# A change to a kernel

A Trainium2 kernel in raw Bass. Each change is traced through the code before it is run; then its result is given, and at the end why.

## The inputs

The reference program's inputs, by name, type and shape:

~~~text
x: float32 [16, 256, 256]
ctx_1024: float32 [16, 256, 256]
L0_xattn_igate_kernel: float32 [768, 8]
L0_xattn_igate_bias: float32 [8]
L0_xattn_fgate_kernel: float32 [768, 8]
L0_xattn_fgate_bias: float32 [8]
L0_xattn_outnorm_weight: float32 [8, 32]
L0_ffn_w12: float32 [8, 1024, 256]
L0_ffn_w3: float32 [8, 256, 512]
L0_ffn_gate_w: float32 [8, 256]
~~~

## The kernel

This version passes the check below. Parts that the changes do not touch are left out, as marked.

~~~python
from contextlib import ExitStack
import numpy as np
import concourse.bass as bass
from concourse import mybir
ALU = mybir.AluOpType
ACT = mybir.ActivationFunctionType
AX = mybir.AxisListType
F32 = mybir.dt.float32
F32R = mybir.dt.float32r
BF16 = mybir.dt.bfloat16
I32 = mybir.dt.int32
U32 = mybir.dt.uint32
P = 128
B, S, E = 16, 256, 256
NH, DH = 8, 32
NE, HID = 8, 512
TOPK = 2
NC = S // P
NK = E // P
HG = P // DH
NG = NH // HG
DV = DH + 1
N = B * S
NT = N // P
TILES = (N * TOPK + NE * (P - 1)) // P
ROWS = N + P
ROW = E + NE
KH = HID // P
NX = 4
KS = float(DH) ** -0.5
LN_EPS, HEAD_EPS, NORM_EPS = 1e-5, 1e-6, 1e-6
PARTS = 3
MASKED = -1e30
def wait(eng, sem, value):
    if isinstance(value, int) and value <= 0:
        return
    eng.wait_ge(sem, value)
class Steps:
    def __init__(self, eng, sem, base):
        self.eng, self.sem, self.base, self.n = eng, sem, base, 0
    def then(self, ins):
        ins.then_inc(self.sem, 1)
        self.n += 1
        self.eng.wait_ge(self.sem, self.base + self.n)
def build(nc, x, ctx, ctxv, ctxT, gkq, gkk, gkv, ibias, fbias, onw, w12T, w3T, gateT, ident, identb,
          maskT, trib, marks, iota, out):
    qT_dram = nc.dram_tensor("qT_scratch", (B, P, NG, S), F32).ap()
    gate_dram = nc.dram_tensor("gate_scratch", (B, 2 * NH, S), F32).ap()
    negM_dram = nc.dram_tensor("negM_scratch", (PARTS, B * NH, S), BF16).ap()
    g_dram = nc.dram_tensor("g_scratch", (B, PARTS, NH, S), BF16).ap()
    table = nc.dram_tensor("token_table", (ROWS, ROW), F32).ap()
# ... lines 52 to 57 left out
    with ExitStack() as stack:
        def sb(name, shape, dt=F32, on=None):
            return (on or stack).enter_context(nc.sbuf_tensor(name, shape, dt))
        def sem(name):
            return stack.enter_context(nc.semaphore(name))
        bank = [stack.enter_context(nc.psum_tensor(f"bank{i}", [P, 512], F32)) for i in range(8)]
        w12h = sb("w12h", [P, NE, NK, 2 * HID], F32R)
        w12l = sb("w12l", [P, NE, NK, 2 * HID], F32R)
        id_f = sb("id_f", [P, P])
# ... lines 67 to 69 left out
        gate_w = sb("gate_w", [P, NK, NE])
        scores = sb("scores", [P, NT, NE])
# ... lines 72 to 76 left out
        onwb = sb("onwb", [P, NH, DH], on=early)
# ... lines 78 to 100 left out
        X = [sb(f"x3_{i}", [P, NC, NH, DH], on=m) for i in range(2)]
        KT = [sb(f"kt{i}", [P, NG, S], on=m) for i in range(2)]
        QBD = [sb(f"qbd{i}", [P, NG, HG, S], on=m) for i in range(2)]
        QTB = [sb(f"qtb{i}", [P, NG, P], on=m) for i in range(2)]
        LG = [sb(f"lg{i}", [PARTS * (NH + 1), S], BF16, on=m) for i in range(2)]
        RM = [sb(f"rm{i}", [PARTS * (NH + 1), NH, S], BF16, on=m) for i in range(2)]
        KN = [sb(f"kn{i}", [P, E], on=m) for i in range(2)]
        AUG = [sb(f"aug{i}", [P, NC, NH, DV], on=m) for i in range(2)]
        VW = [sb(f"vw{i}", [P, NH, DV], on=m) for i in range(2)]
        D = [sb(f"d{i}", [P, HG * P], on=m) for i in range(2)]
        C = [sb(f"c{i}", [P, HG * P], on=m) for i in range(2)]
        KVB = [sb(f"kvb{i}", [P, NG, HG, DV], on=m) for i in range(2)]
        TOT = [sb(f"tot{i}", [P, NC * NH, DV], on=m) for i in range(2)]
        X2N = [sb(f"x2n{i}", [P, NC, E], on=m) for i in range(2)]
        X2T = sb("x2t", [P, NC, NK, P], on=m)
        wabs, wmax, wden, rec, mu, var, z, z2, lnz, zp, sc = (
            sb(n, [P, NC * NH], on=m)
            for n in ("wabs", "wmax", "wden", "rec", "mu", "var", "z_", "z2_", "lnz", "zp", "sc"))
        st3 = sb("st3", [P, NC, 6], on=m)
        mv3 = sb("mv3", [P, NC, 2], on=m)
        lnv3 = sb("lnv3", [P, NC], on=m)
        rs3 = sb("rs3", [P, NC], on=m)
# ... lines 123 to 127 left out
        SCN = NT * NE
        def rt(name, w, dt=F32):
            return sb(name, [P, w], dt, on=r)
# ... lines 131 to 139 left out
        OHP = [rt(f"ohp{i}", P, BF16) for i in range(2)]
        OHJ = [rt(f"ohj{i}", 2 * TILES, BF16) for i in range(2)]
# ... lines 142 to 144 left out
        XG = [sb(f"xg{i}", [P, ROW], on=f) for i in range(NX)]
        XH = [sb(f"xh{i}", [P, NK, P], F32R, on=f) for i in range(2)]
        XL = [sb(f"xl{i}", [P, NK, P], F32R, on=f) for i in range(2)]
        SG = [sb(f"sg{i}", [P, HID], on=f) for i in range(2)]
        HD = [sb(f"hd{i}", [P, HID], on=f) for i in range(2)]
        HT = [sb(f"ht{i}", [P, KH, P], on=f) for i in range(2)]
        YS = [sb(f"ys{i}", [P, E], on=f) for i in range(2)]
        PC = [sb(f"pc{i}", [P, 1], on=f) for i in range(NX)]
        IXG = [sb(f"ixg{i}", [P, 1], U32, on=f) for i in range(NX)]
        IXS = [sb(f"ixs{i}", [P, 1], U32, on=f) for i in range(2)]
        f.close()
        def sems(*names):
            return tuple(sem(n) for n in names)
        def two(name):
            return [sem(f"{name}_{i}") for i in range(2)]
        consts_in, zero_rows, zero_out = sems("consts_in", "zero_rows", "zero_out")
        dve_carrier, pool_carrier = sems("dve_carrier", "pool_carrier")
# ... lines 162 to 168 left out
            "pair_in", "pair_dve", "pair_act", "parts_ready", "parts_out")
        abs_ready, log_ready, g_ready, dcol_ready, cols_psum, cols_ready = sems(
            "abs_ready", "log_ready", "g_ready", "dcol_ready", "cols_psum", "cols_ready")
        wst_in = two("wst_in")
        w_hi, w_lo = sems("w_hi", "w_lo")
        in3, inx, x_out, row_out = two("in3"), two("inx"), two("x_out"), two("row_out")
        zeroed, marks_in = sems("zeroed", "marks_in")
        e_ready, d_ready, s_ready, c_ready = sems("e_ready", "d_ready", "s_ready", "c_ready")
        vw_ready, kv_psum, kvb_ready, pv_group, inter_ready = sems(
            "vw_ready", "kv_psum", "kvb_ready", "pv_group", "inter_ready")
        o0_taken, o1_taken, post_steps, cen_ready, sq_ready = sems(
            "o0_taken", "o1_taken", "post_steps", "cen_ready", "sq_ready")
        z_ready, z_log, zpow_ready, y_ready, mix_steps, x2_ready = sems(
            "z_ready", "z_log", "zpow_ready", "y_ready", "mix_steps", "x2_ready")
        late_steps, var3_log, rstd3, x2n_ready = sems("late_steps", "var3_log", "rstd3", "x2n_ready")
        x2t_psum, x2t_ready, score_psum, score_ready = sems(
            "x2t_psum", "x2t_ready", "score_psum", "score_ready")
        w3_in, r_steps, r_diff, r_exp, r_ones, r_counts, probs_ready, probs_out = sems(
            "w3_in", "r_steps", "r_diff", "r_exp", "r_ones", "r_counts", "probs_ready", "probs_out")
        onehots, inverted, tables = sems("onehots", "inverted", "tables")
# ... lines 189 to 194 left out
        def gating(eng, step):
            for b in range(4):
                step(b, b)
            with eng.Fori(1, B // 4) as it:
                for x in range(4):
                    step(it * 4 + x, x)
            for b in range(B, B + 2):
                step(b, b % 4)
        def mixing(eng, step):
            for b in range(4):
                step(b, b % 2)
            with eng.Fori(2, B // 2) as it:
                step(it * 2, 0)
                step(it * 2 + 1, 1)
            for b in range(B, B + 3):
                step(b, b % 2)
        def has(b, back):
            return not isinstance(b, int) or 0 <= b - back < B
        def expert_tiles(eng, step):
            for j in range(NX):
                step(j, j)
            with eng.Fori(1, TILES // NX) as it:
                for x in range(NX):
                    step(it * NX + x, x)
            for x in range(NX):
                step(TILES // NX * NX + x, x)
        def stages(j):
            if not isinstance(j, int):
                return True, True, True
            return j < TILES, j + 1 < TILES, j >= 1
        N_CONST = 12
# ... lines 226 to 229 left out
        def _(sp):
            for dst, src in ((gq, gkq), (gk, gkk), (gv, gkv), (gate_w, gateT)):
                sp.dma_start(dst[:], src.rearrange("p (k g) -> p k g", k=NK)).then_inc(consts_in, 16)
            for dst, src in ((ib, ibias), (fb, fbias), (id_f, ident), (id_b, identb), (mask4, maskT), (io, iota)):
                sp.dma_start(dst[:], src).then_inc(consts_in, 16)
            sp.dma_start(tri[:], trib.rearrange("p (a q) -> p a q", a=2)).then_inc(consts_in, 16)
            sp.dma_start(onwb[:], onw.rearrange("p (h d) -> p h d", h=NH)).then_inc(consts_in, 16)
            def load_w(piece, i):
                wait(sp, w_lo, piece - 1)
                sp.dma_start(wst[i][:], w12T[:, bass.ds(piece * HID, HID)]).then_inc(wst_in[i], 16)
            def load1(b, x):
                if has(b, 0):
                    wait(sp, q_ready, b - 3)
                    sp.dma_start(X1[x][:], x_t[b]).then_inc(x1_in[x], 16)
                    wait(sp, gates_psum, b - 3)
                    sp.dma_start(CT1[x][:], ctxT_t[b]).then_inc(ct1_in[x], 16)
                    load_w(b, x % 2)
# ... lines 247 to 262 left out
            sp.wait_ge(cols_ready, 1)
            sp.wait_ge(zeroed, 1)
            for i in range(2):
                sp.dma_start(LG[i][0:PARTS, :], marks[0:PARTS, 0:S]).then_inc(marks_in, 16)
                sp.dma_start(RM[i][PARTS:PARTS * (NH + 1), :, :],
                             marks[PARTS:PARTS * (NH + 1), :].rearrange("q (h s) -> q h s", h=NH)
                             ).then_inc(marks_in, 16)
            def store(b, i):
                sp.wait_ge(x2n_ready, b + 1)
                sp.dma_start(out_t[b], X[i][:].rearrange("p c h d -> p c (h d)")).then_inc(x_out[i], 16)
                sp.dma_start(table_t[b], X2N[i][:]).then_inc(row_out[i], 16)
            def step(b, i):
                o = 1 - i
                if has(b, 0):
                    wait(sp, inter_ready, b - 1)
                    sp.dma_start(KT[i][:], ctxT_t[b]).then_inc(in3[i], 16)
                    sp.dma_start(AUG[i][:].rearrange("p c h d -> p c (h d)"), ctxv_t[b]).then_inc(in3[i], 16)
                    sp.dma_start(KN[i][:], ctx_t[b, :, 0, :]).then_inc(in3[i], 16)
                    for j in range(HG):
                        sp.dma_start(QBD[i][j * DH:(j + 1) * DH, :, j, :],
                                     qT_dram[b, j * DH:(j + 1) * DH]).then_inc(in3[i], 16)
                    sp.dma_start(QTB[i][:], qT_dram[b, :, :, P:S]).then_inc(in3[i], 16)
                    sp.dma_start(LG[i][PARTS:, :], g_dram[b].rearrange("q h s -> (q h) s")).then_inc(in3[i], 16)
                    sp.dma_start(RM[i][0:PARTS, :, :],
                                 negM_dram[:, bass.ds(b * NH, NH), :]).then_inc(in3[i], 16)
                if has(b, 3):
                    store(b - 3, o)
                if has(b, 1):
                    wait(sp, x_out[o], 8 * (b - 1 - o))
                    sp.dma_start(X[o][:].rearrange("p c h d -> p c (h d)"), x_t[b - 1]).then_inc(inx[o], 16)
                if has(b, 0):
                    load_w(b + B, i)
            mixing(sp, step)
            for i in range(2):
                sp.wait_ge(x_out[i], 16 * (B // 2))
                sp.wait_ge(row_out[i], 16 * (B // 2))
            sp.wait_ge(score_ready, B)
            for e in range(NE):
                sp.dma_start(w3[:, e], w3T[:, e * KH * E:(e + 1) * KH * E].rearrange(
# ... lines 302 to 308 left out
        def _(act):
            def power(out_, log_, in_, column, counter, n, ready):
                nc.scalar.activation(log_, in_, ACT.Ln, bias=eps[:, column:column + 1]).then_inc(counter, 1)
                act.wait_ge(counter, n)
                nc.scalar.activation(out_, log_, ACT.Exp, scale=-0.5).then_inc(ready, 1)
            def high(piece, i, count):
                act.wait_ge(wst_in[i], count)
                nc.scalar.copy(w12h[:].rearrange("p e k h -> p (e k h)")[:, bass.ds(piece * HID, HID)],
                               wst[i][:]).then_inc(w_hi, 1)
            def stage1(b, x):
# ... lines 319 to 322 left out
                if has(b, 1):
# ... lines 324 to 326 left out
                    wait(act, qT_out[o], 8 * (a_ - o))
                    nc.scalar.copy(QT1[o][:].rearrange("p k s -> p (k s)"), bank[o][:]).then_inc(qT_ready, 1)
                    act.wait_ge(qT_ready, a_ + 1)
                    act.dma_start(qT_dram[a_], QT1[o][:]).then_inc(qT_out[o], 16)
                if has(b, 2):
                    a_ = b - 2
                    act.wait_ge(gates_psum, a_ + 1)
                    wait(act, gate_out[i], 8 * (a_ - i))
                    nc.scalar.copy(GS1[i][:], bank[2 + i][0:2 * NH, 0:S]).then_inc(gates_ready, 1)
                    act.wait_ge(gates_ready, a_ + 1)
                    act.dma_start(gate_dram[a_], GS1[i][:]).then_inc(gate_out[i], 16)
# ... lines 338 to 353 left out
            def step(b, i):
                o = 1 - i
                if has(b, 1):
                    act.wait_ge(pv_group, 2 * NG * (b - 1) + NG)
                    wait(act, x2_ready, b - 2)
                    nc.scalar.copy(TOT[o][:, 0:NH, :].rearrange("p h d -> p (h d)"),
                                   bank[4][:, 0:NH * DV]).then_inc(o0_taken, 1)
                def weights(n):
                    if has(b, 0):
                        k = b * 2 * NG + n
                        act.wait_ge(e_ready, k + 1)
                        wait(act, c_ready, k - 1)
                        nc.scalar.activation(D[n % 2][:], bank[n % 2][:], ACT.Exp).then_inc(d_ready, 1)
                weights(0)
                weights(1)
                if has(b, 0):
                    act.wait_ge(kv_psum, b + 1)
                    wait(act, inter_ready, b - 1)
                    for j in range(HG):
                        lo, hi = j * DH, (j + 1) * DH
                        kv = bank[6][lo:hi, 0:NG * HG * DV].rearrange("p (n j d) -> p n j d", n=NG, j=HG)
                        nc.scalar.mul(KVB[i][lo:hi, :, j, :], kv[:, :, j, :], KS).then_inc(kvb_ready, 1)
                if has(b, 2):
                    act.wait_ge(late_steps, 2 * NC * (b - 1))
                    power(rs3[:], lnv3[:], mv3[:, :, 1], 0, var3_log, b - 1, rstd3)
                weights(2)
                weights(3)
                if has(b, 1):
                    act.wait_ge(cen_ready, b)
                    wait(act, row_out[o], 8 * (b - 1 - o))
                    wait(act, x2t_psum, b - 2)
                    nc.scalar.activation(X2N[o][:].rearrange("p c (h d) -> p (c h) d", h=NH),
                                         TOT[o][:, :, 0:DH], ACT.Square).then_inc(sq_ready, 1)
                if has(b, 2):
                    act.wait_ge(x2t_psum, b - 1)
                    wait(act, score_psum, b - 2)
                    for c in range(NC):
                        nc.scalar.copy(X2T[:, c].rearrange("p k s -> p (k s)"),
                                       bank[6 + c][:, 0:E]).then_inc(x2t_ready, 1)
                if has(b, 1):
                    act.wait_ge(z_ready, b)
                    power(zp[:], lnz[:], z2[:], 1, z_log, b, zpow_ready)
                if has(b, 0):
                    high(b + B, i, 8 * (b - i) + 16 + 16 * (B // 2))
            mixing(act, step)
            act.wait_ge(r_diff, 1)
            nc.scalar.activation(ex[:], first[:], ACT.Exp).then_inc(r_exp, 1)
            def expert(j, x):
                i, o = x % 2, 1 - x % 2
                up, ahead, down = stages(j)
                if down:
                    act.wait_ge(ht_psum, j)
                    wait(act, y_psum, j - 2)
                    nc.scalar.copy(HT[o][:].rearrange("p k s -> p (k s)"), bank[5][:]).then_inc(ht_ready, 1)
                if up:
                    act.wait_ge(up_ready, 2 * j + 1)
                    wait(act, hd_ready, j - 1)
                    nc.scalar.activation(SG[i][:], bank[2 * i][:], ACT.Silu).then_inc(sg_ready, 1)
                if ahead:
                    act.wait_ge(xt_psum, j + 2)
                    wait(act, up_ready, 2 * j)
                    nc.scalar.copy(XH[o][:].rearrange("p k s -> p (k s)"), bank[4][:, 0:E]).then_inc(xh_ready, 1)
                if ahead:
                    weigh(j + 1, (x + 1) % NX)
            def weigh(j, x):
                act.wait_ge(xg_in[x], (16 // NX) * (j - x) + 16)
                wait(act, ys_ready, j - NX + 1)
                e = act.value_load(etab[0:1, bass.ds(j, 1)], min_val=0, max_val=NE - 1)
                nc.scalar.copy(PC[x][:], XG[x][:, bass.ds(e + E, 1)]).then_inc(pc_ready, 1)
            act.wait_ge(tables, 1)
            act.wait_ge(xt_psum, 1)
            nc.scalar.copy(XH[0][:].rearrange("p k s -> p (k s)"), bank[4][:, 0:E]).then_inc(xh_ready, 1)
            weigh(0, 0)
            expert_tiles(act, expert)
        @block.vector
        def _(dve):
# ... lines 430 to 434 left out
            v.memset(eps[:, 1:2], HEAD_EPS).then_inc(eps_set, 1)
            v.tensor_tensor(gc[:], gk[:], gv[:], ALU.add).then_inc(gc_ready, 1)
            def stage1(b, x):
                if has(b, 0):
# ... lines 439 to 464 left out
            st.then(v.tensor_scalar(negM[:], M[:], -1.0, None, ALU.mult))
            v.tensor_tensor(mx[:], cs[:], M[:], ALU.add).then_inc(g_ready, 1)
            for k, src in enumerate((negM, g)):
                for q in range(PARTS):
# ... lines 469 to 478 left out
                dve.wait_ge(qT_out[i], 16 * (B // 2))
            dve.wait_ge(zero_out, 32)
            for i in range(2):
                v.memset(QBD[i][:], 0.0)
                ins = v.memset(KVB[i][:], 0.0)
            ins.then_inc(zeroed, 1)
            K3 = 9
            def heads(t):
                return t[:].unsqueeze(2).broadcast_to([P, NC * NH, DH])
            def step(b, i):
                pb, lb, o = b - 1, b - 2, 1 - i
                main, post, late = has(b, 0), has(b, 1), has(b, 2)
                st = Steps(dve, post_steps, K3 * pb)
                tot_ = TOT[o]
                vals = tot_[:, :, 0:DH]
                def combine(n):
                    if main:
                        k = b * 2 * NG + n
                        dve.wait_ge(s_ready, k + 1)
                        dve.wait_ge(d_ready, k + 1)
                        wait(dve, pv_group, k - 1)
                        v.scalar_tensor_tensor(C[n % 2][:], bank[2 + n % 2][:], KS, D[n % 2][:],
                                               ALU.mult, ALU.mult).then_inc(c_ready, 1)
                if has(b, 3):
                    dve.wait_ge(score_psum, b - 2)
                    v.tensor_copy(scores[:, bass.ds((b - 3) * NC, NC), :],
                                  bank[6][:, 0:NC * NE].rearrange("p (c e) -> p c e", c=NC)).then_inc(score_ready, 1)
                combine(0)
                if late:
                    sl = Steps(dve, late_steps, 2 * NC * lb)
                    dve.wait_ge(x2_ready, lb + 1)
                    for c in range(NC):
                        sl.then(v.bn_stats(st3[:, c, :], X[i][:, c].rearrange("p h d -> p (h d)")))
                    for c in range(NC):
                        dve.sem_inc(dve_carrier, 1)
                        sl.then(v.bn_aggr(mv3[:, c, :], st3[:, c, :]))
                if post:
                    dve.wait_ge(inter_ready, pb + 1)
                    wait(dve, x2_ready, pb - 1)
                    fac = cols[:, 1, bass.ds(pb * NH, NH)].unsqueeze(2).broadcast_to([P, NH, DV])
                    st.then(v.tensor_tensor(tot_[:, NH:, :], bank[7][:, 0:NH * DV].rearrange("p (h d) -> p h d", h=NH),
                                            fac, ALU.mult))
                    v.tensor_tensor(tot_[:, NH:, :], tot_[:, NH:, :],
                                    bank[5][:, 0:NH * DV].rearrange("p (h d) -> p h d", h=NH),
                                    ALU.add).then_inc(o1_taken, 1)
                combine(1)
                if post:
                    dve.wait_ge(o1_taken, pb + 1)
                    dve.wait_ge(o0_taken, pb + 1)
                    sums = tot_[:, :, DH]
                    st.then(v.scalar_tensor_tensor(wabs[:], sums, -1.0, sums, ALU.mult, ALU.max))
                    st.then(v.tensor_tensor(wmax[:].rearrange("p (c h) -> p c h", c=NC),
                                            wabs[:].rearrange("p (c h) -> p c h", c=NC),
                                            cols[:, 2:4, bass.ds(pb * NH, NH)], ALU.max))
                    st.then(v.tensor_scalar(wden[:], wmax[:], NORM_EPS, None, ALU.add))
                    st.then(v.reciprocal(rec[:], wden[:]))
                    st.then(v.tensor_reduce(mu[:], vals, AX.X, ALU.add))
                if late:
                    dve.wait_ge(rstd3, lb + 1)
                    wait(dve, row_out[i], 8 * (lb - i))
                    for c in range(NC):
                        ins = v.tensor_scalar(X2N[i][:, c, :], X[i][:, c].rearrange("p h d -> p (h d)"),
                                              mv3[:, c, 0:1], rs3[:, c:c + 1], ALU.subtract, ALU.mult)
                    ins.then_inc(x2n_ready, 1)
                combine(2)
                if post:
                    v.scalar_tensor_tensor(vals, heads(mu), -1.0 / DH, vals, ALU.mult, ALU.add
                                           ).then_inc(cen_ready, 1)
                combine(3)
                if post:
                    dve.wait_ge(sq_ready, pb + 1)
                    st.then(v.tensor_reduce(var[:], X2N[o][:].rearrange("p c (h d) -> p (c h) d", h=NH), AX.X, ALU.add))
                    st.then(v.scalar_tensor_tensor(z[:], var[:], 1.0 / DH, rec[:], ALU.mult, ALU.mult))
                    v.tensor_tensor(z2[:], z[:], rec[:], ALU.mult).then_inc(z_ready, 1)
                    dve.wait_ge(zpow_ready, pb + 1)
                    st.then(v.tensor_tensor(sc[:], rec[:], zp[:], ALU.mult))
                    v.tensor_tensor(vals, vals, heads(sc), ALU.mult).then_inc(y_ready, 1)
                    assert st.n == K3, st.n
            mixing(dve, step)
            st = Steps(dve, r_steps, 0)
            def te(t):
                return t[:].rearrange("p (t e) -> p t e", e=NE)
            def over_e(t):
                return t[:].unsqueeze(2).broadcast_to([P, NT, NE])
            io_e = io[:, 0:NE].unsqueeze(1).broadcast_to([P, NT, NE])
            dve.wait_ge(score_ready, B)
            for i in range(2):
                dve.wait_ge(x_out[i], 16 * (B // 2))
                dve.wait_ge(row_out[i], 16 * (B // 2))
            def argmax(src, best, onehot):
                st.then(v.tensor_reduce(best[:], src, AX.X, ALU.max))
                st.then(v.tensor_tensor(te(ta), src, over_e(best), ALU.is_equal))
                st.then(v.scalar_tensor_tensor(te(tb), te(ta), float(-NE), io_e, ALU.mult, ALU.add))
                st.then(v.tensor_reduce(first[:], te(tb), AX.X, ALU.min))
                st.then(v.tensor_tensor(te(onehot), te(tb), over_e(first), ALU.is_equal))
            argmax(scores[:], m1, oh1)
            st.then(v.scalar_tensor_tensor(te(s2), te(oh1), -3.0e38, scores[:], ALU.mult, ALU.add))
            argmax(te(s2), m2, oh2)
            v.tensor_tensor(abf[:], oh1[:], oh2[:], ALU.add).then_inc(r_ones, 1)
            st.then(v.memset(zer[:], 0.0))
            v.tensor_tensor(first[:], m2[:], m1[:], ALU.subtract).then_inc(r_diff, 1)
# ... lines 580 to 584 left out
            st.then(v.tensor_tensor(te(tb), te(oh2), over_e(p2), ALU.mult))
            v.tensor_tensor(pw[:], ta[:], tb[:], ALU.add).then_inc(probs_ready, 1)
            dve.wait_ge(r_counts, 1)
            rank = bank[0][:, 0:SCN]
# ... lines 589 to 615 left out
            def onehot(t, k):
                n = t * TOPK + k
                wait(dve, inverted, n - 1)
                v.tensor_scalar(OHP[k][:], io[:, 0:P], pf[:, bass.ds(n, 1)], None, ALU.is_equal)
                v.tensor_scalar(OHJ[k][:, 0:TILES], io[:, 0:TILES], jf[:, bass.ds(n, 1)], io[:, P:P + 1],
                                ALU.is_equal, ALU.mult)
                v.tensor_scalar(OHJ[k][:, TILES:], io[:, 0:TILES], jf[:, bass.ds(n, 1)], io[:, bass.ds(t + 1, 1)],
                                ALU.is_equal, ALU.mult).then_inc(onehots, 1)
            for k in range(TOPK):
                onehot(0, k)
# ... lines 626 to 632 left out
            st.then(v.tensor_tensor(ix[:], ix[:], fil[:], ALU.add))
            v.tensor_scalar(index[:], ix[:], float(-P), None, ALU.add).then_inc(tables, 1)
            def low(j, i):
                dve.wait_ge(xh_ready, j + 1)
                wait(dve, up_ready, 2 * (j - 1))
                v.tensor_tensor(XL[i][:].rearrange("p k s -> p (k s)"), bank[4][:, 0:E],
                                XH[i][:].bitcast(F32).rearrange("p k s -> p (k s)"),
                                ALU.subtract).then_inc(xl_ready, 1)
            def expert(j, x):
                i = x % 2
                up, ahead, down = stages(j)
                if up:
                    dve.wait_ge(sg_ready, j + 1)
                    dve.wait_ge(up_ready, 2 * (j + 1))
                    wait(dve, ht_psum, j - 1)
                    v.tensor_tensor(HD[i][:], SG[i][:], bank[2 * i + 1][:], ALU.mult).then_inc(hd_ready, 1)
                if ahead:
                    low(j + 1, 1 - i)
                if down:
# ... lines 652 to 654 left out
                    wait(dve, y_added, 16 * (j - 2))
                    v.tensor_scalar(YS[o][:], bank[6][:, 0:E], PC[(x - 1) % NX][:, 0:1], None, ALU.mult).then_inc(ys_ready, 1)
            low(0, 0)
            expert_tiles(dve, expert)
        @block.gpsimd
        def _(pool):
            q = nc.gpsimd
            def low(piece, i):
                pool.wait_ge(w_hi, piece + 1)
                at = bass.ds(piece * HID, HID)
                q.tensor_tensor(w12l[:].rearrange("p e k h -> p (e k h)")[:, at], wst[i][:],
                                w12h[:].bitcast(F32).rearrange("p e k h -> p (e k h)")[:, at],
                                ALU.subtract).then_inc(w_lo, 1)
            def stage1(b, x):
                if has(b, 0):
                    low(b, x % 2)
            gating(pool, stage1)
            pool.wait_ge(cols_ready, 1)
            def step(b, i):
                pb, o = b - 1, 1 - i
                if has(b, 0):
                    pool.wait_ge(in3[i], 16 * LOADS3 * ((b - i) // 2 + 1) if isinstance(b, int)
                                 else (b - i) * (8 * LOADS3) + 16 * LOADS3)
                    wait(pool, inter_ready, b - 1)
                    q.tensor_tensor(VW[i][:], AUG[i][:, 0],
                                    cols[:, 0, bass.ds(b * NH, NH)].unsqueeze(2).broadcast_to([P, NH, DV]),
                                    ALU.mult).then_inc(vw_ready, 1)
                    low(b + B, i)
                if has(b, 1):
                    pool.wait_ge(y_ready, pb + 1)
                    for c in range(NC):
                        part = TOT[o][:, c * NH:(c + 1) * NH, 0:DH]
                        q.tensor_tensor(part, part, onwb[:], ALU.mult).then_inc(mix_steps, 1)
                    pool.wait_ge(inx[o], 8 * (pb - o) + 16)
                    for c in range(NC):
                        part = TOT[o][:, c * NH:(c + 1) * NH, 0:DH]
                        pool.wait_ge(mix_steps, NC * pb + c + 1)
                        ins = q.tensor_tensor(X[o][:, c], X[o][:, c], part, ALU.add)
                    ins.then_inc(x2_ready, 1)
            mixing(pool, step)
            def gather(j, x):
                wait(pool, xt_psum, j - NX + 1)
                wait(pool, pc_ready, j - NX + 1)
                pool.sem_inc(pool_carrier, 1)
                q.tensor_copy(IXG[x][:], index[:, bass.ds(j, 1)]).then_inc(ixg_ready, 1)
                pool.wait_ge(ixg_ready, j + 1)
                pool.sem_inc(pool_carrier, 1)
                q.indirect_dma_start(out=XG[x][:], out_offset=None, in_=table,
                                     in_offset=bass.IndirectOffsetOnAxis(ap=IXG[x][:, 0:1], axis=0)
                                     ).then_inc(xg_in[x], 16)
            def add(j, i):
                wait(pool, y_added, 16 * j)
                pool.sem_inc(pool_carrier, 1)
                q.tensor_copy(IXS[i][:], index[:, bass.ds(j, 1)]).then_inc(ixs_ready, 1)
                pool.wait_ge(ixs_ready, j + 1)
                pool.wait_ge(ys_ready, j + 1)
                pool.sem_inc(pool_carrier, 1)
                q.indirect_dma_start(out=out, out_offset=bass.IndirectOffsetOnAxis(ap=IXS[i][:, 0:1], axis=0),
                                     in_=YS[i][:], in_offset=None, compute_op=ALU.add).then_inc(y_added, 16)
            def expert(j, x):
                if not isinstance(j, int) or j + NX - 1 < TILES:
                    gather(j + NX - 1, (x - 1) % NX)
                if stages(j)[2]:
                    add(j - 1, 1 - x % 2)
            pool.wait_ge(tables, 1)
            pool.wait_ge(probs_out, 16)
            for i in range(2):
                pool.wait_ge(x_out[i], 16 * (B // 2))
                pool.wait_ge(row_out[i], 16 * (B // 2))
            pool.wait_ge(zero_out, 32)
            for x in range(NX - 1):
                gather(x, x)
            expert_tiles(pool, expert)
            pool.wait_ge(y_added, 16 * TILES)
        @block.tensor
        def _(pe):
# ... lines 731 to 733 left out
            def turn(b, i):
                pe.wait_ge(q_ready, b + 1)
                wait(pe, qT_ready, b - 1)
                for k in range(NK):
                    for c in range(NC):
                        ins = nc.tensor.transpose(bank[i][:, k * S + c * P:k * S + (c + 1) * P],
                                                  Q1[i][:, c, k * P:(k + 1) * P], id_f[:])
                ins.then_inc(qT_psum, 1)
            def gates(b, x):
                pe.wait_ge(qT_ready, b + 1)
                pe.wait_ge(ct1_in[x], 4 * (b - x) + 16)
                wait(pe, gates_ready, b - 1)
                i = x % 2
                o = bank[2 + i][0:2 * NH, 0:S]
                for k in range(NK):
                    mm(o, gq[:, k, :], QT1[i][:, k, :], start=(k == 0), stop=False)
                for k in range(NK):
                    ins = mm(o, gc[:, k, :], CT1[x][:, k, :], start=False, stop=(k == NK - 1))
                ins.then_inc(gates_psum, 1)
            def stage1(b, x):
                if has(b, 1):
                    turn(b - 1, 1 - x % 2)
                if has(b, 2):
                    gates(b - 2, (x - 2) % 4)
            gating(pe, stage1)
            pe.wait_ge(dcol_ready, 1)
            for k in range(4):
                ins = nc.tensor.transpose(bank[0][:, k * P:(k + 1) * P], dcol[:, k, :], id_f[:])
            ins.then_inc(cols_psum, 1)
            pe.wait_ge(cols_ready, 1)
            pe.wait_ge(marks_in, 64)
            def step(b, i):
                main, late = has(b, 0), has(b, 2)
                def exponents(n):
                    c, hg = n // NG, n % NG
                    k = b * 2 * NG + n
                    wait(pe, d_ready, k - 1)
                    mm(bank[n % 2][:], LG[i][:, c * P:(c + 1) * P],
                       RM[i][:, hg * HG:(hg + 1) * HG, c * P:(c + 1) * P], start=True, stop=False)
                    mm(bank[n % 2][:], id_b[:], mask4[:], start=False, stop=True).then_inc(e_ready, 1)
                    wait(pe, c_ready, k - 1)
                    mm(bank[2 + n % 2][:], KT[i][:, hg, c * P:(c + 1) * P],
                       QBD[i][:, hg, :, c * P:(c + 1) * P], start=True, stop=True).then_inc(s_ready, 1)
                def values(n):
                    c, hg = n // NG, n % NG
                    pe.wait_ge(c_ready, b * 2 * NG + n + 1)
                    if n == 0:
                        wait(pe, o0_taken, b)
                    if n == NG:
                        wait(pe, o1_taken, b)
                    for j in range(HG):
                        h = hg * HG + j
                        ins = mm(bank[4 + c][:, h * DV:(h + 1) * DV], C[n % 2][:, j * P:(j + 1) * P],
                                 AUG[i][:, c, h, :], start=True, stop=True)
                    ins.then_inc(pv_group, 1)
                if main:
                    pe.wait_ge(in3[i], 16 * LOADS3 * ((b - i) // 2 + 1) if isinstance(b, int)
                               else (b - i) * (8 * LOADS3) + 16 * LOADS3)
                    exponents(0)
                    exponents(1)
                    pe.wait_ge(vw_ready, b + 1)
                    wait(pe, score_ready, b - 2)
                    for n in range(NG):
                        ins = mm(bank[6][:, n * HG * DV:(n + 1) * HG * DV], KN[i][:, n * P:(n + 1) * P],
                                 VW[i][:, n * HG:(n + 1) * HG, :], start=True, stop=True)
                    ins.then_inc(kv_psum, 1)
                    values(0)
                    exponents(2)
                    values(1)
                    exponents(3)
                if late:
                    rb = b - 2
                    pe.wait_ge(x2n_ready, rb + 1)
                    pe.wait_ge(kvb_ready, HG * (b + 1) if main else HG * B)
                    wait(pe, score_ready, b - 2)
                    pe.wait_ge(o1_taken, b if main else min(b, B))
                    for c in range(NC):
                        for k in range(NK):
                            ins = nc.tensor.transpose(bank[6 + c][:, k * P:(k + 1) * P],
                                                      X2N[i][:, c, k * P:(k + 1) * P], id_f[:])
                    ins.then_inc(x2t_psum, 1)
                if main:
                    values(2)
                    values(3)
                    pe.wait_ge(kvb_ready, HG * (b + 1))
                    wait(pe, o1_taken, b)
                    wait(pe, x2t_ready, NC * (b - 1))
                    for n in range(NG):
                        ins = mm(bank[7][:, n * HG * DV:(n + 1) * HG * DV], QTB[i][:, n, :],
                                 KVB[i][:, n].rearrange("p j d -> p (j d)"), start=True, stop=True)
                    ins.then_inc(inter_ready, 1)
                if late:
                    pe.wait_ge(x2t_ready, NC * (b - 1))
                    for c in range(NC):
                        for k in range(NK):
                            ins = mm(bank[6][:, c * NE:(c + 1) * NE], X2T[:, c, k, :], gate_w[:, k, :],
                                     start=(k == 0), stop=(k == NK - 1))
                    ins.then_inc(score_psum, 1)
            mixing(pe, step)
            pe.wait_ge(r_ones, 1)
            mm(bank[0][:, 0:SCN], tri[:, 0, :], abf[:], start=True, stop=True)
            mm(bank[0][:, SCN:2 * SCN], tri[:, 1, :], abf[:], start=True, stop=True).then_inc(r_counts, 1)
            def invert(n, k, start=False, stop=False):
                pe.wait_ge(onehots, n + 1)
                mm(bank[1][:, 0:2 * TILES], OHP[k][:], OHJ[k][:], start=start, stop=stop).then_inc(inverted, 1)
            for k in range(TOPK):
                invert(k, k, start=(k == 0))
# ... lines 841 to 845 left out
            def rows(j, x):
                pe.wait_ge(xg_in[x], (16 // NX) * (j - x) + 16)
                wait(pe, xl_ready, j)
                for k in range(NK):
                    ins = nc.tensor.transpose(bank[4][:, k * P:(k + 1) * P], XG[x][:, k * P:(k + 1) * P], id_f[:])
                ins.then_inc(xt_psum, 1)
# ... lines 852 to 854 left out
                def half_up(half):
                    acc = bank[2 * i + half][:]
                    for k in range(NK):
                        wh = w12h[:, bass.ds(e, 1), k, half * HID:(half + 1) * HID].rearrange("p a h -> p (a h)")
                        wl = w12l[:, bass.ds(e, 1), k, half * HID:(half + 1) * HID].rearrange("p a h -> p (a h)")
                        mm(acc, XH[i][:, k, :], wl, start=(k == 0), stop=False)
                        mm(acc, XL[i][:, k, :], wh, start=False, stop=False)
                        ins = mm(acc, XH[i][:, k, :], wh, start=False, stop=(k == NK - 1))
                    ins.then_inc(up_ready, 1)
# ... lines 864 to 891 left out
_OUT = (ROWS, E)
def kernel(x, ctx_1024, L0_xattn_igate_kernel, L0_xattn_igate_bias, L0_xattn_fgate_kernel,
# ... lines 894 to 906 left out
    marks[PARTS:] = np.tile(np.repeat(np.eye(NH), S, axis=1), (PARTS, 1))
    ins = {
# ... lines 909 to 913 left out
        "ibias": np.tile(a["ib"], B)[:, None],
        "fbias": np.tile(a["fb"], B)[:, None],
# ... lines 916 to 921 left out
        "maskT": np.tile(np.where(p > q, MASKED, 0.0), (1, HG)).astype(bf),
# ... lines 923 to 928 left out
    for name, v in ins.items():
        arrays["in_" + name] = np.ascontiguousarray(v)
        args.append(nc.dram_tensor("in_" + name, v.shape, mybir.dt.from_np(v.dtype), kind="ExternalInput").ap())
    args.append(nc.dram_tensor("out_rows", _OUT, F32, kind="ExternalOutput").ap())
# ... lines 933 to 936 left out
~~~

## The check

Each version is built for the chip and then run in the instruction-level simulator with its race detector on. The run must end, and the outputs must be finite and agree with the reference within bounds. A version can fail by a data race, a semaphore race, a deadlock, NaN or inf, wrong values, a read of memory that it has not written, or a refusal by the build. The simulator fills memory that was never written with NaN and refuses most reads of bytes that still belong to an earlier tile. The race detector takes semaphore waits and drains, with what follows from them, as order. Queue order serves between TensorE's matmuls and transposes, except in the row-tile case below; on another engine it does not order a compute instruction's write after an earlier compute instruction's read, whatever the distance. It also counts as data races, when nothing orders them, two engines on one PSUM bank and 32-partition quadrant, reads included; two matmuls from different row tiles of one tiling mode into one bank and quadrant; and two Pool instructions in which different Q7 cores both read or both write the same 16 partitions, the cores being counted from each operand's start partition. A wait on an engine's compute instruction covers its earlier compute instructions. Most reads of SBUF or PSUM bytes last written under another tensor's name are refused, padding included.

## Change 1, to the kernel above

~~~diff
--- before.py
+++ after.py
@@ -112,7 +112,7 @@
         KVB = [sb(f"kvb{i}", [P, NG, HG, DV], on=m) for i in range(2)]
         TOT = [sb(f"tot{i}", [P, NC * NH, DV], on=m) for i in range(2)]
         X2N = [sb(f"x2n{i}", [P, NC, E], on=m) for i in range(2)]
-        X2T = sb("x2t", [P, NC, NK, P], on=m)
+        X2T = sb("x2t", [P, NC * NK, P], on=m)
         wabs, wmax, wden, rec, mu, var, z, z2, lnz, zp, sc = (
             sb(n, [P, NC * NH], on=m)
             for n in ("wabs", "wmax", "wden", "rec", "mu", "var", "z_", "z2_", "lnz", "zp", "sc"))
@@ -172,14 +172,14 @@
         wst_in = two("wst_in")
         w_hi, w_lo = sems("w_hi", "w_lo")
         in3, inx, x_out, row_out = two("in3"), two("inx"), two("x_out"), two("row_out")
-        zeroed, marks_in = sems("zeroed", "marks_in")
+        zeroed, marks_in, y_done = sems("zeroed", "marks_in", "y_done")
         e_ready, d_ready, s_ready, c_ready = sems("e_ready", "d_ready", "s_ready", "c_ready")
         vw_ready, kv_psum, kvb_ready, pv_group, inter_ready = sems(
             "vw_ready", "kv_psum", "kvb_ready", "pv_group", "inter_ready")
         o0_taken, o1_taken, post_steps, cen_ready, sq_ready = sems(
             "o0_taken", "o1_taken", "post_steps", "cen_ready", "sq_ready")
-        z_ready, z_log, zpow_ready, y_ready, mix_steps, x2_ready = sems(
-            "z_ready", "z_log", "zpow_ready", "y_ready", "mix_steps", "x2_ready")
+        z_ready, z_log, zpow_ready, sc_ready, mix_steps, x2_ready = sems(
+            "z_ready", "z_log", "zpow_ready", "sc_ready", "mix_steps", "x2_ready")
         late_steps, var3_log, rstd3, x2n_ready = sems("late_steps", "var3_log", "rstd3", "x2n_ready")
         x2t_psum, x2t_ready, score_psum, score_ready = sems(
             "x2t_psum", "x2t_ready", "score_psum", "score_ready")
@@ -373,23 +373,21 @@
                         lo, hi = j * DH, (j + 1) * DH
                         kv = bank[6][lo:hi, 0:NG * HG * DV].rearrange("p (n j d) -> p n j d", n=NG, j=HG)
                         nc.scalar.mul(KVB[i][lo:hi, :, j, :], kv[:, :, j, :], KS).then_inc(kvb_ready, 1)
-                if has(b, 2):
-                    act.wait_ge(late_steps, 2 * NC * (b - 1))
-                    power(rs3[:], lnv3[:], mv3[:, :, 1], 0, var3_log, b - 1, rstd3)
                 weights(2)
-                weights(3)
                 if has(b, 1):
                     act.wait_ge(cen_ready, b)
                     wait(act, row_out[o], 8 * (b - 1 - o))
                     wait(act, x2t_psum, b - 2)
                     nc.scalar.activation(X2N[o][:].rearrange("p c (h d) -> p (c h) d", h=NH),
                                          TOT[o][:, :, 0:DH], ACT.Square).then_inc(sq_ready, 1)
+                if has(b, 3):
+                    act.wait_ge(x2t_psum, b - 2)
+                    wait(act, score_psum, b - 3)
+                    nc.scalar.copy(X2T[:].rearrange("p k s -> p (k s)"), bank[7][:]).then_inc(x2t_ready, 1)
+                weights(3)
                 if has(b, 2):
-                    act.wait_ge(x2t_psum, b - 1)
-                    wait(act, score_psum, b - 2)
-                    for c in range(NC):
-                        nc.scalar.copy(X2T[:, c].rearrange("p k s -> p (k s)"),
-                                       bank[6 + c][:, 0:E]).then_inc(x2t_ready, 1)
+                    act.wait_ge(late_steps, 2 * NC * (b - 1))
+                    power(rs3[:], lnv3[:], mv3[:, :, 1], 0, var3_log, b - 1, rstd3)
                 if has(b, 1):
                     act.wait_ge(z_ready, b)
                     power(zp[:], lnz[:], z2[:], 1, z_log, b, zpow_ready)
@@ -482,7 +480,7 @@
                 v.memset(QBD[i][:], 0.0)
                 ins = v.memset(KVB[i][:], 0.0)
             ins.then_inc(zeroed, 1)
-            K3 = 9
+            K3 = 7
             def heads(t):
                 return t[:].unsqueeze(2).broadcast_to([P, NC * NH, DH])
             def step(b, i):
@@ -499,19 +497,7 @@
                         wait(dve, pv_group, k - 1)
                         v.scalar_tensor_tensor(C[n % 2][:], bank[2 + n % 2][:], KS, D[n % 2][:],
                                                ALU.mult, ALU.mult).then_inc(c_ready, 1)
-                if has(b, 3):
-                    dve.wait_ge(score_psum, b - 2)
-                    v.tensor_copy(scores[:, bass.ds((b - 3) * NC, NC), :],
-                                  bank[6][:, 0:NC * NE].rearrange("p (c e) -> p c e", c=NC)).then_inc(score_ready, 1)
                 combine(0)
-                if late:
-                    sl = Steps(dve, late_steps, 2 * NC * lb)
-                    dve.wait_ge(x2_ready, lb + 1)
-                    for c in range(NC):
-                        sl.then(v.bn_stats(st3[:, c, :], X[i][:, c].rearrange("p h d -> p (h d)")))
-                    for c in range(NC):
-                        dve.sem_inc(dve_carrier, 1)
-                        sl.then(v.bn_aggr(mv3[:, c, :], st3[:, c, :]))
                 if post:
                     dve.wait_ge(inter_ready, pb + 1)
                     wait(dve, x2_ready, pb - 1)
@@ -531,8 +517,27 @@
                                             wabs[:].rearrange("p (c h) -> p c h", c=NC),
                                             cols[:, 2:4, bass.ds(pb * NH, NH)], ALU.max))
                     st.then(v.tensor_scalar(wden[:], wmax[:], NORM_EPS, None, ALU.add))
-                    st.then(v.reciprocal(rec[:], wden[:]))
+                    v.reciprocal(rec[:], wden[:])
                     st.then(v.tensor_reduce(mu[:], vals, AX.X, ALU.add))
+                    v.scalar_tensor_tensor(vals, heads(mu), -1.0 / DH, vals, ALU.mult, ALU.add
+                                           ).then_inc(cen_ready, 1)
+                combine(2)
+                if late:
+                    sl = Steps(dve, late_steps, 2 * NC * lb)
+                    dve.wait_ge(x2_ready, lb + 1)
+                    v.bn_stats(st3[:, 0, :], X[i][:, 0].rearrange("p h d -> p (h d)")).then_inc(late_steps, 1)
+                    sl.n += 1
+                    for c in range(1, NC):
+                        sl.then(v.bn_stats(st3[:, c, :], X[i][:, c].rearrange("p h d -> p (h d)")))
+                    for c in range(NC):
+                        dve.sem_inc(dve_carrier, 1)
+                        v.bn_aggr(mv3[:, c, :], st3[:, c, :]).then_inc(late_steps, 1)
+                if post:
+                    dve.wait_ge(sq_ready, pb + 1)
+                    st.then(v.tensor_reduce(var[:], X2N[o][:].rearrange("p c (h d) -> p (c h) d", h=NH), AX.X, ALU.add))
+                    st.then(v.scalar_tensor_tensor(z[:], var[:], 1.0 / DH, rec[:], ALU.mult, ALU.mult))
+                    v.tensor_tensor(z2[:], z[:], rec[:], ALU.mult).then_inc(z_ready, 1)
+                combine(3)
                 if late:
                     dve.wait_ge(rstd3, lb + 1)
                     wait(dve, row_out[i], 8 * (lb - i))
@@ -540,20 +545,16 @@
                         ins = v.tensor_scalar(X2N[i][:, c, :], X[i][:, c].rearrange("p h d -> p (h d)"),
                                               mv3[:, c, 0:1], rs3[:, c:c + 1], ALU.subtract, ALU.mult)
                     ins.then_inc(x2n_ready, 1)
-                combine(2)
                 if post:
-                    v.scalar_tensor_tensor(vals, heads(mu), -1.0 / DH, vals, ALU.mult, ALU.add
-                                           ).then_inc(cen_ready, 1)
-                combine(3)
-                if post:
-                    dve.wait_ge(sq_ready, pb + 1)
-                    st.then(v.tensor_reduce(var[:], X2N[o][:].rearrange("p c (h d) -> p (c h) d", h=NH), AX.X, ALU.add))
-                    st.then(v.scalar_tensor_tensor(z[:], var[:], 1.0 / DH, rec[:], ALU.mult, ALU.mult))
-                    v.tensor_tensor(z2[:], z[:], rec[:], ALU.mult).then_inc(z_ready, 1)
                     dve.wait_ge(zpow_ready, pb + 1)
-                    st.then(v.tensor_tensor(sc[:], rec[:], zp[:], ALU.mult))
-                    v.tensor_tensor(vals, vals, heads(sc), ALU.mult).then_inc(y_ready, 1)
+                    wait(dve, y_done, pb)
+                    v.tensor_tensor(sc[:], rec[:], zp[:], ALU.mult).then_inc(sc_ready, 1)
                     assert st.n == K3, st.n
+                if has(b, 3):
+                    dve.wait_ge(score_psum, b - 2)
+                    v.tensor_copy(scores[:, bass.ds((b - 3) * NC, NC), :],
+                                  bank[6][:, NH * DV:NH * DV + NC * NE].rearrange("p (c e) -> p c e", c=NC)
+                                  ).then_inc(score_ready, 1)
             mixing(dve, step)
             st = Steps(dve, r_steps, 0)
             def te(t):
@@ -671,7 +672,7 @@
             gating(pool, stage1)
             pool.wait_ge(cols_ready, 1)
             def step(b, i):
-                pb, o = b - 1, 1 - i
+                pb, o = b - 2, 1 - i
                 if has(b, 0):
                     pool.wait_ge(in3[i], 16 * LOADS3 * ((b - i) // 2 + 1) if isinstance(b, int)
                                  else (b - i) * (8 * LOADS3) + 16 * LOADS3)
@@ -679,18 +680,24 @@
                     q.tensor_tensor(VW[i][:], AUG[i][:, 0],
                                     cols[:, 0, bass.ds(b * NH, NH)].unsqueeze(2).broadcast_to([P, NH, DV]),
                                     ALU.mult).then_inc(vw_ready, 1)
-                    low(b + B, i)
+                if has(b, 2):
+                    parts_ = [TOT[i][:, c * NH:(c + 1) * NH, 0:DH] for c in range(NC)]
+                    pool.wait_ge(sc_ready, pb + 1)
+                    for c in range(NC):
+                        ins = q.tensor_tensor(parts_[c], parts_[c], sc[:, c * NH:(c + 1) * NH].unsqueeze(2)
+                                              .broadcast_to([P, NH, DH]), ALU.mult).then_inc(mix_steps, 1)
+                    for c in range(NC):
+                        pool.wait_ge(mix_steps, 2 * NC * pb + c + 1)
+                        if c == NC - 1:
+                            pool.sem_inc(y_done, 1)
+                        q.tensor_tensor(parts_[c], parts_[c], onwb[:], ALU.mult).then_inc(mix_steps, 1)
+                    pool.wait_ge(inx[i], 8 * (pb - i) + 16)
+                    for c in range(NC):
+                        pool.wait_ge(mix_steps, 2 * NC * pb + NC + c + 1)
+                        ins = q.tensor_tensor(X[i][:, c], X[i][:, c], parts_[c], ALU.add)
+                    ins.then_inc(x2_ready, 1)
                 if has(b, 1):
-                    pool.wait_ge(y_ready, pb + 1)
-                    for c in range(NC):
-                        part = TOT[o][:, c * NH:(c + 1) * NH, 0:DH]
-                        q.tensor_tensor(part, part, onwb[:], ALU.mult).then_inc(mix_steps, 1)
-                    pool.wait_ge(inx[o], 8 * (pb - o) + 16)
-                    for c in range(NC):
-                        part = TOT[o][:, c * NH:(c + 1) * NH, 0:DH]
-                        pool.wait_ge(mix_steps, NC * pb + c + 1)
-                        ins = q.tensor_tensor(X[o][:, c], X[o][:, c], part, ALU.add)
-                    ins.then_inc(x2_ready, 1)
+                    low(b - 1 + B, o)
             mixing(pool, step)
             def gather(j, x):
                 wait(pool, xt_psum, j - NX + 1)
@@ -763,7 +770,7 @@
             pe.wait_ge(cols_ready, 1)
             pe.wait_ge(marks_in, 64)
             def step(b, i):
-                main, late = has(b, 0), has(b, 2)
+                main, late, o = has(b, 0), has(b, 3), 1 - i
                 def exponents(n):
                     c, hg = n // NG, n % NG
                     k = b * 2 * NG + n
@@ -792,43 +799,45 @@
                     exponents(0)
                     exponents(1)
                     pe.wait_ge(vw_ready, b + 1)
-                    wait(pe, score_ready, b - 2)
+                    wait(pe, score_ready, b - 3)
+                    wait(pe, kvb_ready, HG * b)
                     for n in range(NG):
                         ins = mm(bank[6][:, n * HG * DV:(n + 1) * HG * DV], KN[i][:, n * P:(n + 1) * P],
                                  VW[i][:, n * HG:(n + 1) * HG, :], start=True, stop=True)
                     ins.then_inc(kv_psum, 1)
                     values(0)
                     exponents(2)
+                if late:
+                    pe.wait_ge(x2n_ready, b - 2)
+                    pe.wait_ge(o1_taken, min(b, B) if isinstance(b, int) else b)
+                    for n in range(NC * NK):
+                        ins = nc.tensor.transpose(bank[7][:, n * P:(n + 1) * P],
+                                                  X2N[o][:, n // NK, n % NK * P:(n % NK + 1) * P], id_f[:])
+                    ins.then_inc(x2t_psum, 1)
+                if main:
                     values(1)
                     exponents(3)
+                    values(2)
                 if late:
-                    rb = b - 2
-                    pe.wait_ge(x2n_ready, rb + 1)
-                    pe.wait_ge(kvb_ready, HG * (b + 1) if main else HG * B)
-                    wait(pe, score_ready, b - 2)
-                    pe.wait_ge(o1_taken, b if main else min(b, B))
+                    pe.wait_ge(x2t_ready, b - 2)
+                    wait(pe, score_ready, b - 3)
+                    if main:
+                        pe.wait_ge(kvb_ready, HG * (b + 1))
                     for c in range(NC):
+                        at = NH * DV + c * NE
                         for k in range(NK):
-                            ins = nc.tensor.transpose(bank[6 + c][:, k * P:(k + 1) * P],
-                                                      X2N[i][:, c, k * P:(k + 1) * P], id_f[:])
-                    ins.then_inc(x2t_psum, 1)
+                            ins = mm(bank[6][:, at:at + NE], X2T[:, c * NK + k, :], gate_w[:, k, :],
+                                     start=(k == 0), stop=(k == NK - 1))
+                    ins.then_inc(score_psum, 1)
                 if main:
-                    values(2)
                     values(3)
                     pe.wait_ge(kvb_ready, HG * (b + 1))
                     wait(pe, o1_taken, b)
-                    wait(pe, x2t_ready, NC * (b - 1))
+                    wait(pe, x2t_ready, b - 2)
                     for n in range(NG):
                         ins = mm(bank[7][:, n * HG * DV:(n + 1) * HG * DV], QTB[i][:, n, :],
                                  KVB[i][:, n].rearrange("p j d -> p (j d)"), start=True, stop=True)
                     ins.then_inc(inter_ready, 1)
-                if late:
-                    pe.wait_ge(x2t_ready, NC * (b - 1))
-                    for c in range(NC):
-                        for k in range(NK):
-                            ins = mm(bank[6][:, c * NE:(c + 1) * NE], X2T[:, c, k, :], gate_w[:, k, :],
-                                     start=(k == 0), stop=(k == NK - 1))
-                    ins.then_inc(score_psum, 1)
             mixing(pe, step)
             pe.wait_ge(r_ones, 1)
             mm(bank[0][:, 0:SCN], tri[:, 0, :], abf[:], start=True, stop=True)
~~~

### Trace

1. Hunks in order.
   - X2T becomes [P, 4, P].
   - Semaphores: `y_done` added, `y_ready` replaced by `sc_ready`.
   - ACT: the `power(rs3)` call moves after `weights(3)`. The X2T copy moves to `has(b, 3)`, takes all of bank 7, and increments `x2t_ready` once.
   - DVE: K3 goes from 9 to 7. The bn steps move after `combine(2)`, the variance before `combine(3)`, and X2N after it. Only `sc` is made here, and the score copy goes last, from bank 6 columns 264..279.
   - Pool: the mix is for batch b-2 and gains the `sc` multiply. `low` lags one step.
   - PE: late work is for batch b-3. The transposes go to bank 7 and the scores to the bank 6 tail, and `kvb_ready` gains an early wait.

2. Trip counts. `mixing` runs b = 0..3, 4..15 in the loop, then 16..18. `has(b, 3)` covers batches 0..15 at b = 3..18, and `has(b, 2)` covers b = 2..17. At b=18, i=0, o=1, PE reads `X2N[o]`, and batch 15 is odd. The shift fits the three tail steps.

3. X2T layout. Transpose n lands at bank 7 columns n*128 for c = n // 2 and k = n % 2. The copy takes 512 columns into 4*128 words, and PE reads `X2T[:, c * NK + k, :]`. Shapes and order agree.

4. Does K3 match? The `st.then` calls are TOT, wabs, wmax, wden, mu, var and z, so seven. `rec` has no increment, but mu's wait follows it on the same engine and a wait covers earlier instructions, so z reads a finished `rec`. The next step's reciprocal follows the TOT wait, which covers the earlier `sc` read of `rec`.

5. Bank 7 at step b. The inter matmuls of b-1 wrote it, and DVE's first post instruction reads it. PE transposes after `o1_taken` >= min(b, 16), so after that read. ACT copies after `x2t_psum` >= b-2, and PE's inter matmuls wait `x2t_ready` >= b-2. At b=3 that value is 1, the first copy. At 16..18 no inter matmul runs, and the score matmuls wait for the copy before the next transposes. Closed.

6. Bank 6. The kv matmuls of step b wait `score_ready` >= b-3, which is the score copy for batch b-4 made in DVE step b-1, and `kvb_ready` >= 4b, the ACT reads of step b-1. The score matmuls wait `kvb_ready` >= 4(b+1), so ACT no longer reads. DVE reads after `score_psum` >= b-2. Columns 264..279 miss kv's 0..263. The two score groups run one after the other, so the `start` bit clearing, which the Trainium skill's PSUM page gives as bank by quadrant, hits no open group.

7. X2N[o] at step b. It holds normalised batch b-3, written in DVE step b-1 (`x2n_ready` = b-2). PE waits that value and transposes. ACT's Square for batch b-1 overwrites after `x2t_psum` >= b-2 and `row_out[o]` >= 8*(b-1-o), which includes the store of b-3. At b=3 these are 1 and 16. DVE reads the squares after `sq_ready` with a waited reduce, and in step b+1 writes the normalised rows over them. Closed.

8. TOT and `sc`. DVE makes `sc` of batch b-1 in step b after `y_done` >= b-1. Pool raises `y_done` for batch b-2 after `mix_steps` >= 4pb+2, when both multiplies that read `sc` are complete. The `sem_inc` stands directly after that wait. Pool's in-place multiply follows `sc_ready`, and DVE had waited `sq_ready` before that, so ACT's Square read is over. ACT's and DVE's next writes to this TOT at step b+1 wait `x2_ready` >= b-1, batch b-2.

9. Can `mix_steps` be met by the wrong increment? Per batch: multiply 0, multiply 1, onwb 0, onwb 1, giving 4pb+1..4pb+4. All four come from one Pool queue, which the Trainium skill's GPSIMD and PSUM pages describe as first-in first-out, each core taking instructions in order and completion needing all eight. The waits 4pb+1, +2, +3, +4 therefore match in order. Both Pool operands start at partition 0, so the cores' partitions agree.

10. `late_steps`. Two bn_stats then two bn_aggr give 4 per batch. The DVE wait is base+2, which needs both stats. ACT waits 4(b-1), which needs both aggrs. The next batch's stats follow DVE's `rstd3` wait, so none can arrive early. mv3 is rewritten only after a DVE wait that covers the X2N read (b=17: the bn_stats wait). rs3 and lnv3 follow from the same chain.

11. Pool and weights. `low(b - 1 + B, o)` waits `w_hi` >= b+16, raised at the end of ACT step b-1. SP's `load_w(b + B)` waits `w_lo` >= b+15, pieces through b+14, done in Pool step b-1. ACT's `high` in step b needs only that load. The last, `low(31)`, is in step 16. Could a later phase reuse the memory under it? The step 17 `x2_ready` increment follows on Pool and leads through batch 15's X2N and scores to `score_ready` 16, which DVE and SP await. Closed.

12. Deadlock, step b.
   - PE exponents 0, 1, kv, values 0 and exponents 2 need only combine 0, weights 0 and prior steps.
   - The transposes need DVE's o1 (after combine 0 and inter of b-1) and `x2n_ready` from step b-1.
   - DVE combine 1 and centring follow. combine 2 needs exponents 2, weights 2 and values 0.
   - ACT's Square needs centring, the transposes, and SP's store of b-3, which needs step b-1 only.
   - DVE's bn steps need Pool's batch b-2, which needs `sc` from step b-1 and the X load of SP step b-1.
   - The variance needs Square, which precedes weights 3 on ACT.
   - PE values 1, exponents 3 and values 2 need combine 2 at most. combine 3 needs weights 3 and values 1.
   - The score matmuls need ACT's copy, which stands before weights 3. X2N needs rs3 and `sc` needs zp, both after weights 3 with their inputs already made. DVE's score copy is last.
   
   Every edge points forward. The same trace at b=3 and b=16 leaves no cycle.

13. X buffers. Pool writes X[i] of batch b-2 after `inx[i]` >= 8*(pb-i)+16; at pb=2, i=0 that is 32, the second load. SP reloads it at step b+1 only after `x_out` of b-2, whose store follows `x2n_ready`. Closed.

14. New operands: the Pool broadcast multiplies are SBUF float32, ACT reads PSUM, and the PE transposes are float32 into PSUM. All are legal. Net semaphores grow by one.

15. Weighing. No place stayed open. The riskiest new access is Square overwriting X2N[o], which PE transposes in the same step; `wait(act, x2t_psum, b - 2)` closes it. Close behind is the single `sc`, closed by `wait(dve, y_done, pb)`. The forecast is a pass.

Verdict before the run: it passes the check (chance of passing: 88 in 100).

### Result

The version passed the check.

## Why change 1 passed

A near version failed with a data race:

~~~text
PsumBankConflict: PSUM bank conflict (core 0): PE WRITE(bank6) and the earlier DVE READ(bank6) both use PSUM bank 6, partitions 0-31, and nothing orders them: the earlier instruction is DVE instruction #188 and engine PE is only synchronized with DVE instructions through #184.
Prior Instruction I-1721 : DVE TensorCopy wait:S[score_psum]>=1 out=[dt.float32@scores_set:[[256, 128], [1, 16]]] in=[dt.float32@bank6_set+264:[[512, 128], [1, 16]]]  update:S[score_ready]++1
[cut]
~~~

From that version to this one:

~~~diff
--- before.py
+++ after.py
@@ -800,4 +800,5 @@
                     exponents(1)
                     pe.wait_ge(vw_ready, b + 1)
+                    wait(pe, score_ready, b - 3)
                     wait(pe, kvb_ready, HG * b)
                     for n in range(NG):
@@ -821,4 +822,6 @@
                     pe.wait_ge(x2t_ready, b - 2)
                     wait(pe, score_ready, b - 3)
+                    if main:
+                        pe.wait_ge(kvb_ready, HG * (b + 1))
                     for c in range(NC):
                         at = NH * DV + c * NE
~~~

The tight place is PSUM bank 6. The change moves the `scores` copy to the end of each DVE step. It now reads columns 264 to 279, beside kv's 0 to 263. Disjoint columns do not help: the check and the Trainium skill's PSUM page both count bank and 32-partition quadrant.

At b=4, `exponents(0)` and `exponents(1)` wait `c_ready` up to 16, which is `combine(3)` of DVE step 3. After it DVE still issues two `X2N` writes, `sc` and the copy. The kv matmuls come next on PE. The line that holds them back is `wait(pe, score_ready, b - 3)`, which asks for 1 at b=4: the copy of batch 0.

The near version lacks that line before the kv matmuls. Its message names a DVE copy waiting `score_psum` >= 1, reading `bank6_set+264`, DVE instruction #188, with PE synchronized only through #184. If the ids count these four instructions, #184 is `combine(3)` of step 3. The PE write is cut from the message; it is likely the first kv matmul at b=4, since the score matmuls have their own `wait(pe, score_ready, b - 3)`. The rule comes from the check; the message shows the order missing.

On a chip. No chip run of this version is shown, and a pass in the simulator leaves that open.

The trace in hindsight. Step 6 decided it: it says the kv matmuls wait `score_ready` >= b-3, "the score copy for batch b-4 made in DVE step b-1", and that is the line whose absence failed. Step 15 ranked the Square over `X2N[o]` as riskiest, while the near run broke at bank 6. One line of step 12 is too narrow: it says that the first PE group, kv included, needs only combine 0, weights 0 and prior steps, but that group also waits `in3` and `vw_ready` >= b+1, raised by the loads and by Pool in step b. Those lead back to prior steps, so its verdict stands. The pass settles, for the simulator, the deadlock trace of step 12 and the `mix_steps` order of step 9. Step 1's list rested on printed lines only.

To carry over. When a PSUM read is moved later in its engine's step, find the next matmul that writes any column of that bank, and check that its own waits reach past the read's new place, not only past the last instruction that used to follow it.
